# Redistribution of weight loads, row loads, stores and bias splitting across the SP, Pool, Activation and Vector programs

A Trainium2 kernel in raw Bass, reviewed for correctness before it was run.

## The reference

~~~python
import numpy as np
import jax
import jax.numpy as jnp
def _softmax(x, axis=-1):
    return jax.nn.softmax(x, axis=axis)
def _gelu(x):
    return jax.nn.gelu(x, approximate=True)
def _silu(x):
    return jax.nn.silu(x)
def _sigmoid(x):
    return jax.nn.sigmoid(x)
def _layernorm(x, axis=-1, eps=1e-05):
    m = jnp.mean(x, axis=axis, keepdims=True)
    v = jnp.var(x, axis=axis, keepdims=True)
    return (x - m) / jnp.sqrt(v + eps)
def _scatter_add(tgt, idx, src, axis=0):
    return tgt.at[idx].add(src)
def _segment_sum(src, seg, n):
    return jax.ops.segment_sum(src, seg, n)
kernel_name = 'mk_cond_resid_d1_seqx_r4_6f3255'
def setup_inputs(seed: int=0):
    np.random.seed(seed)
    _w = jnp.asarray
    def _rec_inputs():
        import jax
        import jax.numpy as jnp
        _rk = jax.random.key(seed)
        x = -0.0003929 + 0.9999 * jax.random.normal(jax.random.fold_in(_rk, 1), (128, 64, 256), jnp.float32)
        _lenS = 64 - jax.random.randint(jax.random.fold_in(_rk, 7), (128,), 0, max(1, 64 // 4) + 1, jnp.int32)
        _lenS2 = 64 - jax.random.randint(jax.random.fold_in(_rk, 8), (128,), 0, max(1, 64 // 4) + 1, jnp.int32)
        itok_B_0_63 = jax.random.randint(jax.random.fold_in(_rk, 11), (128,), 0, 64, jnp.int32)
        return (x, itok_B_0_63)
    x, itok_B_0_63 = _rec_inputs()
    def _L0_cond_setup():
        import jax, jax.numpy as jnp
        import numpy as np
        NUM_CATEGORIES = 64
        INPUT_DIM = 256
        HIDDEN_DIM = 256
        B = 64
        S = 64
        key = jax.random.key(seed)
        kx, kc, kw = jax.random.split(key, 3)
        x = jax.random.normal(kx, (B, S, INPUT_DIM), dtype=jnp.float32)
        cat_ids = jax.random.randint(kc, (B,), 0, NUM_CATEGORIES, dtype=jnp.int32)
        W = 0.02 * jax.random.normal(kw, (NUM_CATEGORIES, INPUT_DIM, HIDDEN_DIM), dtype=jnp.float32)
        b = jnp.zeros((NUM_CATEGORIES, HIDDEN_DIM), dtype=jnp.float32)
        return {'x': x, 'cat_ids': cat_ids, 'W': W, 'b': b}
    _L0_cond_all = _L0_cond_setup()
    _L0_cond_in = {k: v for k, v in _L0_cond_all.items() if k in ('W', 'b')}
    del _L0_cond_all
    return {'x': x, 'itok_B_0_63': itok_B_0_63, 'L0_cond_W': _L0_cond_in['W'], 'L0_cond_b': _L0_cond_in['b']}
def reference(x, itok_B_0_63, L0_cond_W, L0_cond_b):
    import jax
    import jax.numpy as jnp
    def _L0_cond_ref(x, cat_ids, W, b):
        import jax, jax.numpy as jnp
        import numpy as np
        NUM_CATEGORIES = 64
        INPUT_DIM = 256
        HIDDEN_DIM = 256
        B = 64
        S = 64
        selected_W = W[cat_ids]
        selected_b = b[cat_ids]
        out = jnp.einsum('bsd,bdh->bsh', x, selected_W) + selected_b[:, None, :]
        return out
    x = x + _L0_cond_ref(x, itok_B_0_63, L0_cond_W, L0_cond_b)
    return x
_drawn_inputs = setup_inputs
def setup_inputs(seed=0):
    import zlib
    import numpy as np
    out = dict(_drawn_inputs(seed))
    spreads = {'L0_cond_b': (0.0, 0.1)}
    factors = {}
    for name, (base, spread) in spreads.items():
        noise = np.random.default_rng([zlib.crc32(name.encode()), seed]).standard_normal(out[name].shape)
        drawn = base * np.exp(spread * noise) if base else spread * noise
        out[name] = jnp.asarray(drawn.astype(out[name].dtype))
    for name, factor in factors.items():
        out[name] = (out[name] * factor).astype(out[name].dtype)
    return out
~~~

## The kernel before

This version passed the check below.

~~~python
from contextlib import ExitStack
import concourse.bass as bass
from concourse import mybir
ALU = mybir.AluOpType
AX_X = mybir.AxisListType.X
F32 = mybir.dt.float32
BF16 = mybir.dt.bfloat16
I32 = mybir.dt.int32
P = 128
GROUP = 8
QUAD = 4
PAIR = 2
X_SLOTS = 9
XT_SLOTS = 2
BANKS = 4
WEIGHT_SLOTS = 8
LOADS_IN_FLIGHT = 8
FIRST_X = 3
X_AHEAD = 2
REPORT_BEHIND = 5
SHARED_LOADS = 8
CERTAIN_LOADS = 40
WORD = 4
BITS = 6
TILE = 32
SPLITS = 3
FAR = 1000.0
POOL_GROUPS = 14
PLAN_STEPS = {"samples": 6, "first": 9, "bias": 12, "list": 13, "slots": 15}
STORES_AT = {5: (0,), 6: (1,), 7: (2, 3), 8: (4, 5), 9: (6, 7), 10: (8,), 11: (9,), 12: (10,), 13: (11,), 14: (12,),
             15: (13,)}
def build_cond_residual(nc, x, cat, weights, bias, out):
    B, S, D = x.shape
    C, _, H = weights.shape
    K = D // P
    HALF = P // PAIR
    PAIRS_IN_GROUP = GROUP // PAIR
    QUADS_IN_GROUP = GROUP // QUAD
    QUADS = B // QUAD
    GROUPS = B // GROUP
    PAIRS = B // PAIR
    TILES = B // TILE
    PAIRS_IN_TILE = TILE // PAIR
    ROWS = SPLITS * TILE
    LIST_WORDS = C // WORD
    SLOT_WORDS = B // WORD
    assert B == P and S == HALF and D == H == 2 * P and C == 2 ** BITS and WORD * BITS <= 24
    assert WEIGHT_SLOTS == GROUP and PAIRS_IN_GROUP == WORD and C % LOADS_IN_FLIGHT == 0
    assert REPORT_BEHIND <= LOADS_IN_FLIGHT
    assert all(at >= g + 2 and at + X_AHEAD < g + X_SLOTS + 1 for at in STORES_AT for g in STORES_AT[at])
    x_groups = x.rearrange("(g p h) s d -> g (h s) p d", p=PAIRS_IN_GROUP, h=PAIR)
    out_pairs = out.rearrange("(t h) s d -> (h s) t d", h=PAIR)
    with ExitStack() as ctx:
        def sb(name, shape, dt=F32):
            return ctx.enter_context(nc.sbuf_tensor(name, shape, dt))
        def sem(name):
            return ctx.enter_context(nc.semaphore(name))
        w_all = sb("w_all", [P, C, K, H])
        w_slot = sb("w_slot", [P, WEIGHT_SLOTS, K, H])
        rows = sb("rows", [P, X_SLOTS, PAIRS_IN_GROUP, D])
        xT = sb("xT", [P, XT_SLOTS, K, GROUP, S])
        ident = sb("ident", [P, P])
        zeros = sb("zeros", [P, P])
        is_ahead = sb("is_ahead", [P, P])
        ahead_or_self = sb("ahead_or_self", [P, P])
        iota_part = sb("iota_part", [P, 1])
        iota_far = sb("iota_far", [P, C])
        ones = sb("ones", [P, 1])
        powers = sb("powers", [P, WORD])
        cat_row_i = sb("cat_row_i", [P, B], I32)
        cat_col_i = sb("cat_col_i", [P, 1], I32)
        cat_col = sb("cat_col", [P, 1])
        cat_powers = sb("cat_powers", [P, WORD])
        same_ahead = sb("same_ahead", [P, B])
        how_many_ahead = sb("how_many_ahead", [P, 1])
        is_first = sb("is_first", [P, 1])
        same = sb("same", [P, B])
        has_place = sb("has_place", [P, C])
        place = sb("place", [P, 1])
        place_powers = sb("place_powers", [P, WORD])
        in_category = sb("in_category", [C, TILES, SPLITS, TILE])
        load_words = sb("load_words", [1, LIST_WORDS + 1], I32)
        slot_words = sb("slot_words", [1, SLOT_WORDS], I32)
        bias_nat = sb("bias_nat", [C, H])
        bias_parts = sb("bias_parts", [ROWS, TILES, H], BF16)
        bias_of = sb("bias_of", [ROWS, TILES - 1, H])
        bias_rest0 = sb("bias_rest0", [ROWS, H])
        bias_mid0 = sb("bias_mid0", [ROWS, H], BF16)
        bias_mid = sb("bias_mid", [ROWS, TILES - 1, H], BF16)
        is_sample = sb("is_sample", [ROWS, TILE], BF16)
        rows_of_sample = sb("rows_of_sample", [ROWS, TILE, HALF], BF16)
        xt_ps = [[ctx.enter_context(nc.psum_tensor(f"xt_ps{g}{k}", [P, PAIRS_IN_GROUP, P], F32))
                  for k in range(K)] for g in range(XT_SLOTS)]
        mm_ps = [ctx.enter_context(nc.psum_tensor(f"mm_ps{r}", [P, PAIR, H], F32))
                 for r in range(BANKS)]
        last_pairs_ps = [ps for n in range(QUADS_IN_GROUP) for ps in (
            mm_ps[(QUADS - QUADS_IN_GROUP + n) % BANKS][:, 0, :],
            xt_ps[GROUPS % XT_SLOTS][n][:, :, :].rearrange("p t r -> p (t r)")[:, 0:H])]
        place_ps = mm_ps[0][:, 0, 0:1]
        slot_words_ps = mm_ps[0][0:1, 1, 0:SLOT_WORDS]
        load_words_ps = mm_ps[1][0:1, 0, 0:LIST_WORDS]
        loads_ps = mm_ps[1][0:1, 0, LIST_WORDS:LIST_WORDS + 1]
        bias_ps = [mm_ps[r][0:ROWS, n, :] for r, n in ((2, 0), (1, 1), (3, 0), (3, 1))]
        cats_loaded = sem("cats_loaded")
        bias_loaded = sem("bias_loaded")
        zeros_set = sem("zeros_set")
        consts_ready = sem("consts_ready")
        plan_step = sem("plan_step")
        plan_products = sem("plan_products")
        plan_read = sem("plan_read")
        bias_copied = sem("bias_copied")
        bias_step = sem("bias_step")
        rows_spread = sem("rows_spread")
        first_bias_ready = sem("first_bias_ready")
        bias_ready = sem("bias_ready")
        w_loaded = [sem(f"w_loaded{n}") for n in range(LOADS_IN_FLIGHT)]
        w_loads_done = sem("w_loads_done")
        x_loaded = [sem(f"x_loaded{n}") for n in range(GROUPS)]
        stored = [sem(f"stored{n}") for n in range(X_SLOTS)]
        last_stored = sem("last_stored")
        halves_transposed = sem("halves_transposed")
        xT_ready = sem("xT_ready")
        even_weights_ready = sem("even_weights_ready")
        odd_weights_ready = sem("odd_weights_ready")
        pairs_done = sem("pairs_done")
        sums_added = sem("sums_added")
        last_group = QUADS - QUADS_IN_GROUP
        def words_read(engine, words, most):
            return nc.values_load_multi_w_load_instructions(words, engines=[engine], min_val=0, max_val=most)[1]
        def part(word, n):
            return (word >> (BITS * n)) & (C - 1)
        def load_weights(engine, n, c, **how):
            engine.dma_start(w_all[:, n, :, :],
                             weights[bass.ds(c, 1), :, :].rearrange("c (k p) h -> p (c k) h", p=P), **how
                             ).then_inc(w_loaded[n % LOADS_IN_FLIGHT], 16)
        def stores_until(g):
            return 16 * QUADS_IN_GROUP * (g // X_SLOTS + 1)
        def load_rows(engine, g):
            engine.dma_start(rows[:, g % X_SLOTS, :, :], x_groups[g]).then_inc(x_loaded[g], 16)
        def store_quad(engine, q, done):
            g, n = q // QUADS_IN_GROUP, q % QUADS_IN_GROUP
            engine.dma_start(out_pairs[:, PAIR * q:PAIR * (q + 1), :],
                             rows[:, g % X_SLOTS, PAIR * n:PAIR * (n + 1), :]).then_inc(done, 16)
        def store_pair(engine, p, done):
            t = PAIRS - PAIRS_IN_GROUP + p
            engine.dma_start(out_pairs[:, t:t + 1, :],
                             rows[:, (GROUPS - 1) % X_SLOTS, p:p + 1, :]).then_inc(done, 16)
        block = ctx.enter_context(nc.Block())
        @block.sync
        def _(sp):
            sp.dma_start(cat_row_i[:, :], cat.partition_broadcast(P)).then_inc(cats_loaded, 16)
            sp.dma_start(cat_col_i[:, :], cat.rearrange("(b a) -> b a", a=1)).then_inc(cats_loaded, 16)
            def report(n):
                sp.wait_ge(w_loaded[n % LOADS_IN_FLIGHT], 16 * (n // LOADS_IN_FLIGHT + 1))
                sp.sem_inc(w_loads_done, 1)
            load_rows(sp, 0)
            sp.dma_start(bias_nat[:, :], bias).then_inc(bias_loaded, 16)
            sp.wait_ge(cats_loaded, 32)
            for g in range(1, FIRST_X):
                load_rows(sp, g)
            sp.wait_ge(plan_read, 1)
            for n in range(C):
                if n % WORD == 0:
                    word = words_read(mybir.EngineType.SP, load_words[0:1, n // WORD:n // WORD + 1],
                                      2 ** (WORD * BITS) - 1)[0]
                if n == CERTAIN_LOADS:
                    loads = words_read(mybir.EngineType.SP, load_words[0:1, LIST_WORDS:LIST_WORDS + 1], C)[0]
                if n >= REPORT_BEHIND:
                    report(n - REPORT_BEHIND)
                if n >= CERTAIN_LOADS:
                    load_weights(sp, n, part(word, n % WORD), cond=loads > n)
                elif n >= SHARED_LOADS or n % PAIR == 1:
                    load_weights(sp, n, part(word, n % WORD))
            for n in range(C - REPORT_BEHIND, C):
                report(n)
            for q in range(QUADS_IN_GROUP * POOL_GROUPS, last_group):
                sp.wait_ge(sums_added, q + 1)
                store_quad(sp, q, last_stored)
            for p in range(0, PAIRS_IN_GROUP, PAIR):
                sp.wait_ge(sums_added, last_group + p + 1)
                store_pair(sp, p, last_stored)
            for g in range(POOL_GROUPS - X_SLOTS, POOL_GROUPS):
                sp.wait_ge(stored[g % X_SLOTS], stores_until(g))
            sp.wait_ge(last_stored, 16 * (last_group - QUADS_IN_GROUP * POOL_GROUPS + PAIRS_IN_GROUP))
        @block.gpsimd
        def _(pool):
            pool.memset(zeros[:, :], 0.0).then_inc(zeros_set, 1)
            pool.wait_ge(zeros_set, 1)
            pool.affine_select(out=ident[:, :], in_=zeros[:, :], compare_op=ALU.not_equal, fill=1.0, base=0,
                               pattern=[[-1, P]], channel_multiplier=1).then_inc(consts_ready, 1)
            pool.affine_select(out=is_ahead[:, :], in_=zeros[:, :], compare_op=ALU.is_ge, fill=1.0, base=0,
                               pattern=[[1, P]], channel_multiplier=-1).then_inc(consts_ready, 1)
            pool.affine_select(out=ahead_or_self[:, :], in_=zeros[:, :], compare_op=ALU.is_ge, fill=1.0, base=0,
                               pattern=[[-1, P]], channel_multiplier=1).then_inc(zeros_set, 1)
            pool.wait_ge(zeros_set, 2)
            pool.affine_select(out=ahead_or_self[:, :], in_=ahead_or_self[:, :], compare_op=ALU.not_equal, fill=-FAR,
                               base=0, pattern=[[-1, P]], channel_multiplier=1).then_inc(consts_ready, 1)
            pool.iota(iota_far[:, :], [[1, C]], base=-int(FAR), channel_multiplier=0,
                      allow_small_or_imprecise_dtypes=True).then_inc(consts_ready, 1)
            pool.iota(iota_part[:, :], [[0, 1]], base=0, channel_multiplier=1,
                      allow_small_or_imprecise_dtypes=True).then_inc(consts_ready, 1)
            pool.wait_ge(plan_step, PLAN_STEPS["samples"])
            pool.tensor_copy(rows_of_sample[:, :, :], is_sample[:, :].unsqueeze(2).broadcast_to([ROWS, TILE, HALF])
                             ).then_inc(rows_spread, 1)
            T0, T1, T2 = slice(0, ROWS), slice(TILE, 2 * TILE), slice(2 * TILE, ROWS)
            pool.wait_ge(bias_copied, 2)
            pool.tensor_copy(bias_parts[T0, 1:TILES, :], bias_of[T0, :, :]).then_inc(bias_step, 1)
            pool.wait_ge(bias_step, 1)
            pool.tensor_tensor(bias_of[T0, :, :], bias_of[T0, :, :], bias_parts[T0, 1:TILES, :], ALU.subtract
                               ).then_inc(bias_step, 1)
            pool.wait_ge(bias_step, 2)
            pool.tensor_copy(bias_parts[T1, 1:TILES, :], bias_of[T1, :, :]).then_inc(bias_ready, 1)
            pool.tensor_copy(bias_mid[T2, :, :], bias_of[T2, :, :]).then_inc(bias_step, 1)
            pool.wait_ge(bias_step, 3)
            pool.tensor_tensor(bias_parts[T2, 1:TILES, :], bias_of[T2, :, :], bias_mid[T2, :, :], ALU.subtract
                               ).then_inc(bias_ready, 1)
            for at in range(1, GROUPS):
                pool.wait_ge(halves_transposed, K * (at + 1))
                g = at + X_AHEAD
                if g < GROUPS:
                    if g >= X_SLOTS:
                        pool.wait_ge(stored[g % X_SLOTS], stores_until(g - X_SLOTS))
                    load_rows(pool, g)
                for g in STORES_AT.get(at, ()):
                    for q in range(QUADS_IN_GROUP * g, QUADS_IN_GROUP * (g + 1)):
                        pool.wait_ge(sums_added, q + 1)
                        store_quad(pool, q, stored[g % X_SLOTS])
        def slots_of(engine, g, half):
            n = PAIR * g + half
            word = words_read(engine, slot_words[0:1, n:n + 1], 2 ** (WORD * BITS) - 1)[0]
            return [part(word, p) for p in range(WORD)]
        def copy_weights(eng, copy, c, g, p, half, ready):
            if g >= 1:
                eng.wait_ge(pairs_done, PAIRS_IN_GROUP * (g - 1) + p + 1)
            eng.wait_ge(w_loads_done, c + 1)
            copy(w_slot[:, PAIR * p + half, :, :].rearrange("p k h -> p (k h)"),
                 w_all[:, bass.ds(c, 1), :, :].rearrange("p c k h -> p (c k h)")).then_inc(ready, 1)
        @block.scalar
        def _(act):
            def x_half(g, k):
                if g >= XT_SLOTS:
                    act.wait_ge(pairs_done, PAIRS_IN_GROUP * (g - XT_SLOTS + 1))
                act.wait_ge(halves_transposed, K * g + k + 1)
                slot = g % XT_SLOTS
                nc.scalar.copy(xT[:, slot, k].rearrange("p j s -> p (j s)"),
                               xt_ps[slot][k][:, :, :].rearrange("p t r -> p (t r)")).then_inc(xT_ready, 1)
            act.wait_ge(cats_loaded, 32)
            load_weights(act, 0, words_read(mybir.EngineType.Activation, cat_row_i[0:1, 0:1], C - 1)[0])
            act.wait_ge(plan_read, 1)
            for n in range(PAIR, SHARED_LOADS, PAIR):
                if n == PAIR or n % WORD == 0:
                    word = words_read(mybir.EngineType.Activation, load_words[0:1, n // WORD:n // WORD + 1],
                                      2 ** (WORD * BITS) - 1)[0]
                load_weights(act, n, part(word, n % WORD))
            for k in range(K):
                x_half(0, k)
            act.wait_ge(plan_read, 2)
            slots = slots_of(mybir.EngineType.Activation, 0, 1)
            act.wait_ge(plan_products, 5)
            nc.scalar.copy(bias_of[:, 0, :], bias_ps[1]).then_inc(bias_copied, 1)
            nc.scalar.copy(bias_of[:, 1:TILES - 1, :], mm_ps[3][0:ROWS, :, :]).then_inc(bias_copied, 1)
            for g in range(GROUPS):
                if g >= 1:
                    for k in range(K):
                        x_half(g, k)
                now = slots
                if g + 1 < GROUPS:
                    slots = slots_of(mybir.EngineType.Activation, g + 1, 1)
                for p in range(PAIRS_IN_GROUP):
                    copy_weights(act, nc.scalar.copy, now[p], g, p, 1, odd_weights_ready)
            for p in range(1, PAIRS_IN_GROUP, PAIR):
                act.wait_ge(sums_added, last_group + p + 1)
                store_pair(act, p, last_stored)
        @block.vector
        def _(dve):
            steps = [0]
            def step(instruction):
                steps[0] += 1
                instruction.then_inc(plan_step, 1)
                dve.wait_ge(plan_step, steps[0])
            V = nc.vector
            V.memset(ones[:, :], 1.0).then_inc(plan_step, 1)
            for n in range(WORD):
                V.memset(powers[:, n:n + 1], float(2 ** (BITS * n))).then_inc(plan_step, 1)
            dve.wait_ge(consts_ready, 1)
            V.tensor_reduce(is_sample[:, :], ident[0:ROWS, 0:ROWS].rearrange("p (a c) -> p c a", c=TILE),
                            AX_X, ALU.max).then_inc(plan_step, 1)
            steps[0] += 2 + WORD
            assert steps[0] == PLAN_STEPS["samples"]
            dve.wait_ge(cats_loaded, 32)
            step(V.tensor_copy(cat_col[:, :], cat_col_i[:, :]))
            dve.wait_ge(consts_ready, 2)
            step(V.scalar_tensor_tensor(out=same_ahead[:, :], in0=cat_row_i[:, :], scalar=cat_col[:, 0:1],
                                        in1=is_ahead[:, :], op0=ALU.is_equal, op1=ALU.mult,
                                        accum_out=how_many_ahead[:, 0:1]))
            step(V.tensor_scalar(is_first[:, :], how_many_ahead[:, :], 0.0, None, ALU.is_equal))
            assert steps[0] == PLAN_STEPS["first"]
            V.tensor_scalar(cat_powers[:, :], powers[:, :], cat_col[:, 0:1], None, ALU.mult).then_inc(plan_step, 1)
            V.tensor_scalar(same[:, :], cat_row_i[:, :], cat_col[:, 0:1], None, ALU.is_equal).then_inc(plan_step, 1)
            dve.wait_ge(consts_ready, 5)
            V.tensor_scalar(in_category[:, :, :, :], cat_row_i[0:C, :].rearrange("c (t n) -> c t n", n=TILE)
                            .unsqueeze(2).broadcast_to([C, TILES, SPLITS, TILE]),
                            iota_part[0:C, 0:1], None, ALU.is_equal).then_inc(plan_step, 1)
            steps[0] += 3
            assert steps[0] == PLAN_STEPS["bias"]
            dve.wait_ge(plan_products, 1)
            step(V.tensor_scalar(has_place[:, :], iota_far[:, :], place_ps, None, ALU.is_equal))
            assert steps[0] == PLAN_STEPS["list"]
            step(V.tensor_scalar(place[:, :], place_ps, FAR, is_first[:, 0:1], ALU.add, ALU.mult))
            step(V.tensor_scalar(place_powers[:, :], powers[:, :], place[:, 0:1], None, ALU.mult))
            assert steps[0] == PLAN_STEPS["slots"]
            dve.wait_ge(plan_products, 2)
            V.tensor_copy(load_words[:, :], mm_ps[1][0:1, 0, 0:LIST_WORDS + 1]).then_inc(plan_read, 1)
            dve.wait_ge(plan_products, 3)
            V.tensor_copy(slot_words[:, :], slot_words_ps).then_inc(plan_read, 1)
            dve.wait_ge(plan_read, 2)
            slots = slots_of(mybir.EngineType.DVE, 0, 0)
            T0, T1, T2 = slice(0, ROWS), slice(TILE, 2 * TILE), slice(2 * TILE, ROWS)
            dve.wait_ge(plan_products, 4)
            step(V.tensor_copy(bias_parts[T0, 0, :], bias_ps[0]))
            step(V.tensor_tensor(bias_rest0[T0, :], bias_ps[0], bias_parts[T0, 0, :], ALU.subtract))
            V.tensor_copy(bias_parts[T1, 0, :], bias_rest0[T1, :]).then_inc(first_bias_ready, 1)
            step(V.tensor_copy(bias_mid0[T2, :], bias_rest0[T2, :]))
            V.tensor_tensor(bias_parts[T2, 0, :], bias_rest0[T2, :], bias_mid0[T2, :], ALU.subtract
                            ).then_inc(first_bias_ready, 1)
            def add_rows(to, sums):
                V.tensor_tensor(to, sums, to, ALU.add).then_inc(sums_added, 1)
            for p in range(PAIRS_IN_GROUP):
                copy_weights(dve, V.tensor_copy, slots[p], 0, p, 0, even_weights_ready)
            slots = slots_of(mybir.EngineType.DVE, 1, 0)
            for g in range(GROUPS - 1):
                now, slots = slots, slots_of(mybir.EngineType.DVE, g + 2, 0) if g + 2 < GROUPS else None
                for n in range(QUADS_IN_GROUP):
                    q = QUADS_IN_GROUP * g + n
                    dve.wait_ge(pairs_done, PAIR * (q + 1))
                    add_rows(rows[:, g % X_SLOTS, PAIR * n:PAIR * (n + 1), :], mm_ps[q % BANKS][:, :, :])
                    for p in range(PAIR * n, PAIR * n + PAIR):
                        copy_weights(dve, V.tensor_copy, now[p], g + 1, p, 0, even_weights_ready)
            for p in range(PAIRS_IN_GROUP):
                dve.wait_ge(pairs_done, PAIRS - PAIRS_IN_GROUP + p + 1)
                add_rows(rows[:, (GROUPS - 1) % X_SLOTS, p, :], last_pairs_ps[p])
        @block.tensor
        def _(pe):
            T = nc.tensor
            def transpose_half(g, k):
                for p in range(PAIRS_IN_GROUP):
                    last = T.transpose(xt_ps[g % XT_SLOTS][k][:, p, :], rows[:, g % X_SLOTS, p, k * P:(k + 1) * P],
                                       ident[:, :])
                last.then_inc(halves_transposed, 1)
            def bias_of_tile(t):
                return T.matmul(bias_ps[t], in_category[:, t, :, :].rearrange("c a n -> c (a n)"), bias_nat[:, :],
                                start=True, stop=True)
            pe.wait_ge(plan_step, PLAN_STEPS["first"])
            pe.wait_ge(consts_ready, 3)
            T.matmul(place_ps, ahead_or_self[:, :], is_first[:, :], start=True, stop=True).then_inc(plan_products, 1)
            pe.wait_ge(plan_step, PLAN_STEPS["list"])
            for n in range(WORD):
                T.matmul(load_words_ps, cat_powers[:, n:n + 1], has_place[:, n::WORD],
                         start=(n == 0), stop=(n == WORD - 1))
            T.matmul(loads_ps, is_first[:, :], ones[:, :], start=True, stop=True).then_inc(plan_products, 1)
            pe.wait_ge(plan_step, PLAN_STEPS["slots"])
            for n in range(WORD):
                last = T.matmul(slot_words_ps, place_powers[:, n:n + 1],
                                same[:, :].rearrange("p (g t h) -> p t g h", t=WORD, h=PAIR)[:, n],
                                start=(n == 0), stop=(n == WORD - 1))
            last.then_inc(plan_products, 1)
            pe.wait_ge(bias_loaded, 16)
            bias_of_tile(0).then_inc(plan_products, 1)
            pe.wait_ge(x_loaded[0], 16)
            for k in range(K):
                transpose_half(0, k)
            pe.wait_ge(plan_read, 1)
            for t in range(1, TILES):
                last = bias_of_tile(t)
            last.then_inc(plan_products, 1)
            def group(g):
                def sums(pair):
                    if g == GROUPS - 1:
                        return last_pairs_ps[pair]
                    return mm_ps[(QUADS_IN_GROUP * g + pair // PAIR) % BANKS][:, pair % PAIR, :]
                slot = g % XT_SLOTS
                if g + 1 < GROUPS:
                    pe.wait_ge(x_loaded[g + 1], 16)
                    for k in range(K):
                        if g + 1 >= XT_SLOTS:
                            pe.wait_ge(xT_ready, K * (g + 1 - XT_SLOTS) + k + 1)
                        transpose_half(g + 1, k)
                pe.wait_ge(xT_ready, K * (g + 1))
                if g == 0:
                    pe.wait_ge(first_bias_ready, 2)
                    pe.wait_ge(rows_spread, 1)
                    pe.wait_ge(bias_copied, 2)
                if PAIRS_IN_GROUP * g == PAIRS_IN_TILE:
                    pe.wait_ge(bias_ready, 2)
                for pair in range(PAIRS_IN_GROUP):
                    t = PAIRS_IN_GROUP * g + pair
                    q = t // PAIR
                    if pair % PAIR == 0 and q >= BANKS:
                        pe.wait_ge(sums_added, q - BANKS + 1)
                    sample = PAIR * (t % PAIRS_IN_TILE)
                    T.matmul(sums(pair), rows_of_sample[:, sample:sample + PAIR, :].rearrange("r h s -> r (h s)"),
                             bias_parts[:, t // PAIRS_IN_TILE, :],
                             start=(pair % PAIR == 0 or g == GROUPS - 1), stop=False, skip_group_check=True)
                for pair in range(PAIRS_IN_GROUP):
                    t = PAIRS_IN_GROUP * g + pair
                    to = sums(pair)
                    pe.wait_ge(even_weights_ready, t + 1)
                    pe.wait_ge(odd_weights_ready, t + 1)
                    for k in range(K):
                        for half in range(PAIR):
                            j = PAIR * pair + half
                            last = T.matmul(to[HALF * half:HALF * (half + 1), :],
                                            xT[:, slot, k, j, :], w_slot[:, j, k, :],
                                            start=False, stop=(k == K - 1), skip_group_check=True)
                    last.then_inc(pairs_done, 1)
            for g in range(GROUPS):
                group(g)
_INS = ["x", "itok_B_0_63", "L0_cond_W", "L0_cond_b"]
def kernel(**inputs):
    import numpy as np
    import concourse.bacc as bacc
    from concourse.bass_utils import run_bass_kernel_spmd
    nc = bacc.Bacc("TRN2", target_bir_lowering=False, num_devices=1)
    arrays, args = {}, []
    for name in _INS:
        a = np.ascontiguousarray(inputs[name])
        arrays[f"in_{name}"] = a
        args.append(nc.dram_tensor(f"in_{name}", a.shape, mybir.dt.from_np(a.dtype), kind="ExternalInput").ap())
    shape = inputs["x"].shape
    out = nc.dram_tensor("out", shape, mybir.dt.float32, kind="ExternalOutput").ap()
    build_cond_residual(nc, *args, out)
    result = run_bass_kernel_spmd(nc, [arrays], core_ids=[0])
    return result.results[0]["out"]
~~~

## The change

The change gives each queue one main job. After the first four weight matrices, Pool issues all weight loads and interleaves the row loads from group 2 on at fixed points. SP reports finished weight loads and issues nearly all stores. The three-way bf16 split of the gathered bias moves from Pool to Vector, one tile of 32 samples at a time, in gaps between the first groups. Two tables, guarded by assertions, fix where row loads and early stores fall relative to weight loads and reports.

~~~diff
--- before.py
+++ after.py
@@ -14,22 +14,19 @@
 XT_SLOTS = 2
 BANKS = 4
 WEIGHT_SLOTS = 8
 LOADS_IN_FLIGHT = 8
-FIRST_X = 3
-X_AHEAD = 2
-REPORT_BEHIND = 5
-SHARED_LOADS = 8
+FIRST_X = 2
+FIRST_LOADS = 4
 CERTAIN_LOADS = 40
 WORD = 4
 BITS = 6
 TILE = 32
 SPLITS = 3
 FAR = 1000.0
-POOL_GROUPS = 14
 PLAN_STEPS = {"samples": 6, "first": 9, "bias": 12, "list": 13, "slots": 15}
-STORES_AT = {5: (0,), 6: (1,), 7: (2, 3), 8: (4, 5), 9: (6, 7), 10: (8,), 11: (9,), 12: (10,), 13: (11,), 14: (12,),
-             15: (13,)}
+X_AFTER_LOAD = {2: 8, 3: 13, 4: 19, 5: 24, 6: 29, 7: 33, 8: 37, 9: 40, 10: 43, 11: 46, 12: 48, 13: 50, 14: 55, 15: 60}
+STORE_AFTER_REPORTS = {0: 34, 1: 37, 2: 40, 3: 42, 4: 44, 5: 51, 6: 59}
 def build_cond_residual(nc, x, cat, weights, bias, out):
     B, S, D = x.shape
     C, _, H = weights.shape
     K = D // P
@@ -45,10 +42,11 @@
     LIST_WORDS = C // WORD
     SLOT_WORDS = B // WORD
     assert B == P and S == HALF and D == H == 2 * P and C == 2 ** BITS and WORD * BITS <= 24
     assert WEIGHT_SLOTS == GROUP and PAIRS_IN_GROUP == WORD and C % LOADS_IN_FLIGHT == 0
-    assert REPORT_BEHIND <= LOADS_IN_FLIGHT
-    assert all(at >= g + 2 and at + X_AHEAD < g + X_SLOTS + 1 for at in STORES_AT for g in STORES_AT[at])
+    assert FIRST_LOADS == WORD
+    assert all(at >= min(C, GROUP * (g + 1) + QUAD - 1) for g, at in STORE_AFTER_REPORTS.items())
+    assert all(X_AFTER_LOAD[g + X_SLOTS] + 1 >= STORE_AFTER_REPORTS[g] for g in range(GROUPS - X_SLOTS))
     x_groups = x.rearrange("(g p h) s d -> g (h s) p d", p=PAIRS_IN_GROUP, h=PAIR)
     out_pairs = out.rearrange("(t h) s d -> (h s) t d", h=PAIR)
     with ExitStack() as ctx:
         def sb(name, shape, dt=F32):
@@ -83,11 +81,10 @@
         slot_words = sb("slot_words", [1, SLOT_WORDS], I32)
         bias_nat = sb("bias_nat", [C, H])
         bias_parts = sb("bias_parts", [ROWS, TILES, H], BF16)
         bias_of = sb("bias_of", [ROWS, TILES - 1, H])
-        bias_rest0 = sb("bias_rest0", [ROWS, H])
-        bias_mid0 = sb("bias_mid0", [ROWS, H], BF16)
-        bias_mid = sb("bias_mid", [ROWS, TILES - 1, H], BF16)
+        bias_rest = sb("bias_rest", [ROWS, H])
+        bias_mid = sb("bias_mid", [ROWS, H], BF16)
         is_sample = sb("is_sample", [ROWS, TILE], BF16)
         rows_of_sample = sb("rows_of_sample", [ROWS, TILE, HALF], BF16)
         xt_ps = [[ctx.enter_context(nc.psum_tensor(f"xt_ps{g}{k}", [P, PAIRS_IN_GROUP, P], F32))
                   for k in range(K)] for g in range(XT_SLOTS)]
@@ -110,10 +107,10 @@
         plan_read = sem("plan_read")
         bias_copied = sem("bias_copied")
         bias_step = sem("bias_step")
         rows_spread = sem("rows_spread")
-        first_bias_ready = sem("first_bias_ready")
         bias_ready = sem("bias_ready")
+        first_w_loaded = [sem(f"first_w_loaded{n}") for n in range(FIRST_LOADS)]
         w_loaded = [sem(f"w_loaded{n}") for n in range(LOADS_IN_FLIGHT)]
         w_loads_done = sem("w_loads_done")
         x_loaded = [sem(f"x_loaded{n}") for n in range(GROUPS)]
         stored = [sem(f"stored{n}") for n in range(X_SLOTS)]
@@ -131,9 +128,9 @@
             return (word >> (BITS * n)) & (C - 1)
         def load_weights(engine, n, c, **how):
             engine.dma_start(w_all[:, n, :, :],
                              weights[bass.ds(c, 1), :, :].rearrange("c (k p) h -> p (c k) h", p=P), **how
-                             ).then_inc(w_loaded[n % LOADS_IN_FLIGHT], 16)
+                             ).then_inc(first_w_loaded[n] if n < FIRST_LOADS else w_loaded[n % LOADS_IN_FLIGHT], 16)
         def stores_until(g):
             return 16 * QUADS_IN_GROUP * (g // X_SLOTS + 1)
         def load_rows(engine, g):
             engine.dma_start(rows[:, g % X_SLOTS, :, :], x_groups[g]).then_inc(x_loaded[g], 16)
@@ -148,41 +145,37 @@
         block = ctx.enter_context(nc.Block())
         @block.sync
         def _(sp):
             sp.dma_start(cat_row_i[:, :], cat.partition_broadcast(P)).then_inc(cats_loaded, 16)
-            sp.dma_start(cat_col_i[:, :], cat.rearrange("(b a) -> b a", a=1)).then_inc(cats_loaded, 16)
-            def report(n):
-                sp.wait_ge(w_loaded[n % LOADS_IN_FLIGHT], 16 * (n // LOADS_IN_FLIGHT + 1))
-                sp.sem_inc(w_loads_done, 1)
             load_rows(sp, 0)
             sp.dma_start(bias_nat[:, :], bias).then_inc(bias_loaded, 16)
             sp.wait_ge(cats_loaded, 32)
             for g in range(1, FIRST_X):
                 load_rows(sp, g)
             sp.wait_ge(plan_read, 1)
+            word = words_read(mybir.EngineType.SP, load_words[0:1, 0:1], 2 ** (WORD * BITS) - 1)[0]
+            for n in range(1, FIRST_LOADS):
+                load_weights(sp, n, part(word, n))
             for n in range(C):
-                if n % WORD == 0:
-                    word = words_read(mybir.EngineType.SP, load_words[0:1, n // WORD:n // WORD + 1],
-                                      2 ** (WORD * BITS) - 1)[0]
-                if n == CERTAIN_LOADS:
-                    loads = words_read(mybir.EngineType.SP, load_words[0:1, LIST_WORDS:LIST_WORDS + 1], C)[0]
-                if n >= REPORT_BEHIND:
-                    report(n - REPORT_BEHIND)
-                if n >= CERTAIN_LOADS:
-                    load_weights(sp, n, part(word, n % WORD), cond=loads > n)
-                elif n >= SHARED_LOADS or n % PAIR == 1:
-                    load_weights(sp, n, part(word, n % WORD))
-            for n in range(C - REPORT_BEHIND, C):
-                report(n)
-            for q in range(QUADS_IN_GROUP * POOL_GROUPS, last_group):
+                if n < FIRST_LOADS:
+                    sp.wait_ge(first_w_loaded[n], 16)
+                else:
+                    sp.wait_ge(w_loaded[n % LOADS_IN_FLIGHT], 16 * ((n - FIRST_LOADS) // LOADS_IN_FLIGHT + 1))
+                sp.sem_inc(w_loads_done, 1)
+                for g, after in STORE_AFTER_REPORTS.items():
+                    if after == n + 1:
+                        for q in range(QUADS_IN_GROUP * g, QUADS_IN_GROUP * (g + 1)):
+                            sp.wait_ge(sums_added, q + 1)
+                            store_quad(sp, q, stored[g % X_SLOTS])
+            for q in range(QUADS_IN_GROUP * len(STORE_AFTER_REPORTS), last_group):
                 sp.wait_ge(sums_added, q + 1)
-                store_quad(sp, q, last_stored)
+                store_quad(sp, q, stored[q // QUADS_IN_GROUP % X_SLOTS])
             for p in range(0, PAIRS_IN_GROUP, PAIR):
                 sp.wait_ge(sums_added, last_group + p + 1)
                 store_pair(sp, p, last_stored)
-            for g in range(POOL_GROUPS - X_SLOTS, POOL_GROUPS):
+            for g in range(GROUPS - X_SLOTS - 1, GROUPS - 1):
                 sp.wait_ge(stored[g % X_SLOTS], stores_until(g))
-            sp.wait_ge(last_stored, 16 * (last_group - QUADS_IN_GROUP * POOL_GROUPS + PAIRS_IN_GROUP))
+            sp.wait_ge(last_stored, 16 * PAIRS_IN_GROUP)
         @block.gpsimd
         def _(pool):
             pool.memset(zeros[:, :], 0.0).then_inc(zeros_set, 1)
             pool.wait_ge(zeros_set, 1)
@@ -201,31 +194,26 @@
                       allow_small_or_imprecise_dtypes=True).then_inc(consts_ready, 1)
             pool.wait_ge(plan_step, PLAN_STEPS["samples"])
             pool.tensor_copy(rows_of_sample[:, :, :], is_sample[:, :].unsqueeze(2).broadcast_to([ROWS, TILE, HALF])
                              ).then_inc(rows_spread, 1)
-            T0, T1, T2 = slice(0, ROWS), slice(TILE, 2 * TILE), slice(2 * TILE, ROWS)
-            pool.wait_ge(bias_copied, 2)
-            pool.tensor_copy(bias_parts[T0, 1:TILES, :], bias_of[T0, :, :]).then_inc(bias_step, 1)
-            pool.wait_ge(bias_step, 1)
-            pool.tensor_tensor(bias_of[T0, :, :], bias_of[T0, :, :], bias_parts[T0, 1:TILES, :], ALU.subtract
-                               ).then_inc(bias_step, 1)
-            pool.wait_ge(bias_step, 2)
-            pool.tensor_copy(bias_parts[T1, 1:TILES, :], bias_of[T1, :, :]).then_inc(bias_ready, 1)
-            pool.tensor_copy(bias_mid[T2, :, :], bias_of[T2, :, :]).then_inc(bias_step, 1)
-            pool.wait_ge(bias_step, 3)
-            pool.tensor_tensor(bias_parts[T2, 1:TILES, :], bias_of[T2, :, :], bias_mid[T2, :, :], ALU.subtract
-                               ).then_inc(bias_ready, 1)
-            for at in range(1, GROUPS):
-                pool.wait_ge(halves_transposed, K * (at + 1))
-                g = at + X_AHEAD
-                if g < GROUPS:
-                    if g >= X_SLOTS:
-                        pool.wait_ge(stored[g % X_SLOTS], stores_until(g - X_SLOTS))
-                    load_rows(pool, g)
-                for g in STORES_AT.get(at, ()):
-                    for q in range(QUADS_IN_GROUP * g, QUADS_IN_GROUP * (g + 1)):
-                        pool.wait_ge(sums_added, q + 1)
-                        store_quad(pool, q, stored[g % X_SLOTS])
+            pool.wait_ge(plan_read, 1)
+            for n in range(FIRST_LOADS, C):
+                if n % WORD == 0:
+                    word = words_read(mybir.EngineType.Pool, load_words[0:1, n // WORD:n // WORD + 1],
+                                      2 ** (WORD * BITS) - 1)[0]
+                if n == CERTAIN_LOADS:
+                    loads = words_read(mybir.EngineType.Pool, load_words[0:1, LIST_WORDS:LIST_WORDS + 1], C)[0]
+                if n >= FIRST_LOADS + LOADS_IN_FLIGHT:
+                    pool.wait_ge(w_loads_done, n - LOADS_IN_FLIGHT + 1)
+                if n >= CERTAIN_LOADS:
+                    load_weights(pool, n, part(word, n % WORD), cond=loads > n)
+                else:
+                    load_weights(pool, n, part(word, n % WORD))
+                for g, after in X_AFTER_LOAD.items():
+                    if after == n:
+                        if g >= X_SLOTS:
+                            pool.wait_ge(stored[g % X_SLOTS], stores_until(g - X_SLOTS))
+                        load_rows(pool, g)
         def slots_of(engine, g, half):
             n = PAIR * g + half
             word = words_read(engine, slot_words[0:1, n:n + 1], 2 ** (WORD * BITS) - 1)[0]
             return [part(word, p) for p in range(WORD)]
@@ -243,16 +231,11 @@
                 act.wait_ge(halves_transposed, K * g + k + 1)
                 slot = g % XT_SLOTS
                 nc.scalar.copy(xT[:, slot, k].rearrange("p j s -> p (j s)"),
                                xt_ps[slot][k][:, :, :].rearrange("p t r -> p (t r)")).then_inc(xT_ready, 1)
+            act.dma_start(cat_col_i[:, :], cat.rearrange("(b a) -> b a", a=1)).then_inc(cats_loaded, 16)
             act.wait_ge(cats_loaded, 32)
             load_weights(act, 0, words_read(mybir.EngineType.Activation, cat_row_i[0:1, 0:1], C - 1)[0])
-            act.wait_ge(plan_read, 1)
-            for n in range(PAIR, SHARED_LOADS, PAIR):
-                if n == PAIR or n % WORD == 0:
-                    word = words_read(mybir.EngineType.Activation, load_words[0:1, n // WORD:n // WORD + 1],
-                                      2 ** (WORD * BITS) - 1)[0]
-                load_weights(act, n, part(word, n % WORD))
             for k in range(K):
                 x_half(0, k)
             act.wait_ge(plan_read, 2)
             slots = slots_of(mybir.EngineType.Activation, 0, 1)
@@ -314,16 +297,23 @@
             dve.wait_ge(plan_products, 3)
             V.tensor_copy(slot_words[:, :], slot_words_ps).then_inc(plan_read, 1)
             dve.wait_ge(plan_read, 2)
             slots = slots_of(mybir.EngineType.DVE, 0, 0)
-            T0, T1, T2 = slice(0, ROWS), slice(TILE, 2 * TILE), slice(2 * TILE, ROWS)
+            splits = [0]
+            def split(instruction):
+                splits[0] += 1
+                instruction.then_inc(bias_step, 1)
+                dve.wait_ge(bias_step, splits[0])
+            def split_bias(t, whole):
+                all3, second, third = slice(0, ROWS), slice(TILE, 2 * TILE), slice(2 * TILE, ROWS)
+                split(V.tensor_copy(bias_parts[all3, t, :], whole))
+                split(V.tensor_tensor(bias_rest[all3, :], whole, bias_parts[all3, t, :], ALU.subtract))
+                split(V.tensor_copy(bias_mid[third, :], bias_rest[third, :]))
+                V.tensor_copy(bias_parts[second, t, :], bias_rest[second, :]).then_inc(bias_ready, 1)
+                V.tensor_tensor(bias_parts[third, t, :], bias_rest[third, :], bias_mid[third, :], ALU.subtract
+                                ).then_inc(bias_ready, 1)
             dve.wait_ge(plan_products, 4)
-            step(V.tensor_copy(bias_parts[T0, 0, :], bias_ps[0]))
-            step(V.tensor_tensor(bias_rest0[T0, :], bias_ps[0], bias_parts[T0, 0, :], ALU.subtract))
-            V.tensor_copy(bias_parts[T1, 0, :], bias_rest0[T1, :]).then_inc(first_bias_ready, 1)
-            step(V.tensor_copy(bias_mid0[T2, :], bias_rest0[T2, :]))
-            V.tensor_tensor(bias_parts[T2, 0, :], bias_rest0[T2, :], bias_mid0[T2, :], ALU.subtract
-                            ).then_inc(first_bias_ready, 1)
+            split_bias(0, bias_ps[0])
             def add_rows(to, sums):
                 V.tensor_tensor(to, sums, to, ALU.add).then_inc(sums_added, 1)
             for p in range(PAIRS_IN_GROUP):
                 copy_weights(dve, V.tensor_copy, slots[p], 0, p, 0, even_weights_ready)
@@ -335,8 +325,12 @@
                     dve.wait_ge(pairs_done, PAIR * (q + 1))
                     add_rows(rows[:, g % X_SLOTS, PAIR * n:PAIR * (n + 1), :], mm_ps[q % BANKS][:, :, :])
                     for p in range(PAIR * n, PAIR * n + PAIR):
                         copy_weights(dve, V.tensor_copy, now[p], g + 1, p, 0, even_weights_ready)
+                if g + 1 < TILES:
+                    dve.wait_ge(bias_copied, 2)
+                    dve.wait_ge(bias_ready, PAIR * (g + 1))
+                    split_bias(g + 1, bias_of[:, g, :])
             for p in range(PAIRS_IN_GROUP):
                 dve.wait_ge(pairs_done, PAIRS - PAIRS_IN_GROUP + p + 1)
                 add_rows(rows[:, (GROUPS - 1) % X_SLOTS, p, :], last_pairs_ps[p])
         @block.tensor
@@ -386,13 +380,13 @@
                             pe.wait_ge(xT_ready, K * (g + 1 - XT_SLOTS) + k + 1)
                         transpose_half(g + 1, k)
                 pe.wait_ge(xT_ready, K * (g + 1))
                 if g == 0:
-                    pe.wait_ge(first_bias_ready, 2)
+                    pe.wait_ge(bias_ready, PAIR)
                     pe.wait_ge(rows_spread, 1)
                     pe.wait_ge(bias_copied, 2)
-                if PAIRS_IN_GROUP * g == PAIRS_IN_TILE:
-                    pe.wait_ge(bias_ready, 2)
+                if PAIRS_IN_GROUP * g % PAIRS_IN_TILE == 0:
+                    pe.wait_ge(bias_ready, PAIR * (PAIRS_IN_GROUP * g // PAIRS_IN_TILE + 1))
                 for pair in range(PAIRS_IN_GROUP):
                     t = PAIRS_IN_GROUP * g + pair
                     q = t // PAIR
                     if pair % PAIR == 0 and q >= BANKS:
~~~

## The check

The check is the build for the chip, then a run in the instruction-level simulator with its race detector on. The run must end, and the outputs must be finite and agree with the reference within bounds. The ways it can end:

A. it passes
B. a data race: two accesses to the same memory (SBUF, PSUM or DRAM) that nothing orders, a PSUM bank conflict among them
C. a semaphore race: a wait that different increments can meet, or an increment or clear that is not ordered with a wait and can change what the wait sees
D. deadlock or hang: instructions wait on each other for ever, whether the build finds the cycle, the simulator stops, or the run times out
E. NaN or inf turns up in an output or on the way
F. wrong values: finite, but they differ from the reference by more than the check allows
G. a read of memory that was never written or still holds another tile's data, or an access out of bounds
H. the build refuses the kernel: no space, an operand or instruction that the hardware rules do not allow, or a check of the builder such as low-precision accumulation
I. the chip stops the program with an error

## The review, before the run

**Highest risk: a cycle between Pool and SP.** Pool stops at `pool.wait_ge(stored[g % X_SLOTS], stores_until(g - X_SLOTS))`. SP stops at `sp.wait_ge(sums_added, q + 1)`, and no report is made while it waits.

- To store group g, SP needs `STORE_AFTER_REPORTS[g]` finished loads. When Pool blocks for row group g+9, `X_AFTER_LOAD[g+9]+1` loads have been issued. The pairs for g=0..6 are 41/34, 44/37, 47/40, 49/42, 51/44, 56/51 and 61/59, so all suffice.
- The sums of group g sit behind Vector's even-half copies for pairs 0 and 1 of group g+1. The highest place there is 8(g+1)+2, so 8(g+1)+3 reports are needed. For g=3..6 that is 35, 43, 51 and 59 against 42, 44, 51 and 59. The last two are exact but sufficient.
- PE transposes group g+1 before summing group g, so `x_loaded[g+1]` is needed too. For g=6 that is row group 7, issued after load 33. Pool needs only 26 reports to get past load 33, and 59 are made when SP waits, so this is safe.
- Activation's odd copies for group g need at most 8g+8 reports, which is fewer than Vector needs.

**Weight-load semaphores.** Loads 0..3 have their own `first_w_loaded[n]`: load 0 from Activation, loads 1 to 3 from SP. Load n≥4 uses `w_loaded[n % 8]`, and SP waits for `16 * ((n - 4) // 8 + 1)`. That gives 16 for n=4, 7, 8 and 11, 32 for n=12, 112 for n=59 and 128 for n=63, matching the loads on each semaphore. Pool reuses a semaphore only after `w_loads_done >= n - 7`. By then SP has passed its wait on load n-8, so no two loads share a semaphore in flight.

**Stores.** Each group from 0 to 14 adds 2×16 to `stored[g % 9]`. Pool waits for 32. Stores of group g+9 cannot start until their rows arrive, which is after that wait. SP's final waits are 32 for groups 6 to 8 and 64 for groups 9 to 14. `last_stored` receives four pair stores, 64 in all, and the wait is 64. Groups 0 to 6 come from the table and `range(14, 30)` covers groups 7 to 14; none is missed or repeated.

**Row slots.** The refill is ordered through transpose, sums, Vector's add, the SP store and Pool's wait. Groups 0 and 1 come from SP, and keys 2..15 cover the rest.

**Bias split.** Three `bias_step` increments per tile match `splits`, ordering every read after write. `bias_rest` and `bias_mid` are reused only after `dve.wait_ge(bias_ready, PAIR * (g + 1))`, so both last readers of the previous tile have finished. PE waits for 2, 4, 6 and 8 at groups 0, 4, 8 and 12; Vector finishes tile t right after group t-1. Tile 0 reads `mm_ps[2]`, which PE overwrites in group 1, after `bias_ready` reached 2. `bias_of` is guarded by `bias_copied` at 2. The high, middle and low pieces match the old arithmetic. Operand partitions start at 0, 32 and 64, equal within each instruction.

**Other points found safe.**
- `cats_loaded` gets 16 each from SP and Activation, and every waiter wants the full 32.
- Pool and SP read `load_words` after `plan_read` reaches 1.
- Activation dropping its `plan_read` 1 wait exposes nothing: `x_half` depends on `halves_transposed`, and `slots_of` still waits for 2.
- PSUM still uses eight banks with the same users. SBUF use shrinks.
- Skipped loads leave `w_all` slots unwritten, but no place refers to them.
- Pool now has up to eight weight loads of 256 one-KiB runs outstanding, plus some row loads. This is far below the descriptor scratch.

**Least trusted place.** `load_weights(pool, n, part(word, n % WORD), cond=loads > n)` moves conditional loads with a register address from a hardware-generated queue to Pool's software-generated one. SP reports all 64 loads, so a skipped load must still raise its semaphore there, as it did on SP. The code does not prove this, but nothing shown forbids it.

Chances: A 84%, B 3%, C 2%, D 5%, E 0.5%, F 1%, G 1%, H 3%, I 0.5%.

Forecast: A

## The result

The version passed the check. It also gave the right result on a Trainium2 chip.

## Why

The version held in the simulator with the race detector on, and once on a chip. The explanation below comes from reading the code; no run with a line changed is shown.

**Pool and SP do not block each other.** Pool issues load `n`, then, where the table says so, stops at `pool.wait_ge(stored[g % X_SLOTS], stores_until(g - X_SLOTS))`. Later loads come after that wait in Pool's code. SP reports loads in order and stops for a store only after `STORE_AFTER_REPORTS[g]` reports.

When Pool stops for row groups 9 to 15, 41, 44, 47, 49, 51, 56 and 61 loads have been issued. SP needs 34, 37, 40, 42, 44, 51 and 59 to reach the stores. The assertion over `X_AFTER_LOAD` states this. If that assertion were removed and `X_AFTER_LOAD[9]` were 32, Pool would wait for the store of group 0 with loads 0 to 32 issued. SP would sit earlier, at its wait for load 33, which follows Pool's wait in Pool's code. Not run.

**SP and Vector do not block each other.** SP makes no report while it waits at `sp.wait_ge(sums_added, q + 1)`. Vector's second addition of group `g` comes after the even copies of pairs 0 and 1 of group `g + 1`. A sample's place is never above its own index, so the highest place there is 8(g+1)+2, and `eng.wait_ge(w_loads_done, c + 1)` asks for at most 8(g+1)+3.

For groups 5 and 6 that is 51 and 59, exactly the table's values. With 50 in place of 51, and the assertion over `STORE_AFTER_REPORTS.items()` that rejects it removed, SP would stop after 50 reports. Vector could stand before its second addition of group 5, waiting for report 51, which comes later in SP's code. Not run.

**Load semaphores.** Loads 0 to 3 have `first_w_loaded[n]`. Each later load uses `w_loaded[n % 8]`, and SP waits for `16 * ((n - FIRST_LOADS) // LOADS_IN_FLIGHT + 1)`: 16 at loads 4 and 11, 32 at 12, 112 at 59, 128 at 63. From load 12 on, Pool waits for `n - LOADS_IN_FLIGHT + 1` reports before load `n`, so load `n - 8` has been reported. A wait one lower would allow two loads in flight on one semaphore, whose count could then be filled by increments of both. The DMA page of the Trainium skill ("DMA: Bandwidth & Descriptors") describes that fault.

**Row slots.** Each group from 0 to 14 adds 32 to its slot's `stored`. Pool waits for 32 before refilling. SP's closing waits are 32 for groups 6 to 8 and 64 for groups 9 to 14. `last_stored` gets 64 from four pair stores.

**Bias scratch.** `bias_rest` and `bias_mid` now serve all four tiles. The two final instructions of a tile carry only `bias_ready`, and `dve.wait_ge(bias_ready, PAIR * (g + 1))` completes both before the next tile rewrites the scratch. For tile 1, PE's wait for `bias_ready` at 2 and Vector's wait on `pairs_done` also order that reuse. PE waits for 2, 4, 6 and 8 at groups 0, 4, 8 and 12, and Vector prepares tiles 1 to 3 after groups 0 to 2. Tile 0's PSUM source is read before `bias_ready` reaches 2, which PE awaits before its first sums.

**What is not settled.** The exact bounds of 51 and 59 are reached only if each of the first 51, or 59, samples brings a new category. Draws from 64 categories hardly ever do this, so the run says little about those bounds; the arithmetic and the assertion over `STORE_AFTER_REPORTS.items()` carry them. With 128 draws about 55 distinct categories are expected, so some conditional loads were probably skipped, but the count in the run is not shown.

## On a chip

A simulator pass leaves open the real timing of the loads moved to Pool: the Trainium skill ("SBUF — State Buffer") says Pool's descriptor writing is held off while Vector runs a 2-port copy, and float32 SBUF copies such as the even weight copies can be of that kind. By the code this can only delay a load, since every consumer waits for a full count. The right result on the chip is consistent with this, for the inputs of that run.

## The review in hindsight

The forecast was right. The deciding step set the loads issued against the reports needed, "41/34, 44/37, 47/40, 49/42, 51/44, 56/51 and 61/59". It then worked out Vector's need of 8(g+1)+3 reports and found 51 and 59 "exact but sufficient". Those two counts, with the review's checks of `x_loaded` and of Activation's odd copies, cover the new places it found where SP, Pool and Vector could hold one another. The semaphore values at loads 12, 59 and 63 and the reuse of the bias scratch were also worked out correctly.

Two points were weaker. The claim that Pool's outstanding loads are "far below the descriptor scratch" gives the size of one weight load, 256 runs, but never counts the scratch or the row loads of 512 runs each. The effect of a skipped conditional load on its semaphore was named as the least trusted place and left open. The finished run supports the assumption if any load was skipped, which is likely but not shown.

## What to carry to other kernels

When one queue both reports progress and waits for results, count at each blocking wait how many reports the result can need in the worst data case, and compare that with the reports already made. When another queue issues the loads, make the same count for its own blocking waits. Write both bounds as assertions, because random inputs may never reach them. When scratch becomes shared between rounds, check that the next round waits for the last readers of the one before, even on the same engine.
